# A change to a kernel

A Trainium2 kernel in raw Bass. Each change is traced through the code before it is run; then its result is given, and at the end why.

## The inputs

From the reference program:

~~~python
kernel_name = 'mk_seq_preln_d1_jaxref_r4_45ac32'
~~~

The reference program's inputs, by name, type and shape:

~~~text
L0_attn_x: float32 [2, 2048, 256]
L0_attn_W_B: float32 [16, 256]
L0_attn_W_C: float32 [16, 256]
L0_attn_W_dt1: float32 [64, 256]
L0_attn_W_dt2: float32 [256, 64]
L0_attn_b_dt2: float32 [256]
L0_attn_log_A: float32 [256, 16]
L0_attn_D_skip: float32 [256]
L0_ffn_Wr: float32 [256, 8]
L0_ffn_br: float32 [8]
L0_ffn_W1: float32 [8, 256, 1024]
L0_ffn_b1: float32 [8, 1024]
L0_ffn_W2: float32 [8, 1024, 256]
L0_ffn_b2: float32 [8, 256]
~~~

## The kernel

This version passes the check below. Parts that the changes do not touch are left out, as marked.

~~~python
from contextlib import ExitStack
from itertools import accumulate
import numpy as np
import concourse.bass as bass
from concourse import mybir
F32 = mybir.dt.float32
BF16 = mybir.dt.bfloat16
U32 = mybir.dt.uint32
ALU = mybir.AluOpType
ACT = mybir.ActivationFunctionType
AX = mybir.AxisListType
P = 128
B, T, D = 2, 2048, 256
N = 16
R = 64
E, H = 8, 1024
ROWS = B * T
TC = 512
NC = T // TC
NQ = B * NC
TI = TC // P
KD = D // P
KH = H // P
# ... lines 24 to 28 left out
NT = NQ * TI
KEPT = [m // N % NC < NC - 1 for m in range(N * NQ)]
KEPT_POOL = [0, *accumulate(k and POOLED[KD * m] for m, k in enumerate(KEPT))]
KEPT_VECTOR = [0, *accumulate(k and not POOLED[KD * m] for m, k in enumerate(KEPT))]
POOL_PAIRS = [m for m in range(N * NQ) if POOLED[KD * m]]
HALF = P // 2
# ... lines 35 to 49 stand in the diff
    OFF[_name] = (_at, _at + _w)
    _at += _w
SW = _at
FIRST = ("xn0", "xn1", "bcd", "dt2_0", "brow", "dt2_1", "vlast")
FIRST_BANK = (1, 0, 1, 0, 1, 1, 0)
# ... lines 55 to 57 left out
def hops(q):
    if q + 1 < NQ:
        at = {1: ("cbt", q), 3: ("xn0", q + 1), 4: ("xn1", q + 1), 5: ("bcd", q + 1), 6: ("brow", q + 1),
# ... lines 61 to 65 left out
    else:
        at = {1: ("cbt", q), 3: ("u01", q), 4: ("u23", q), 6: ("lists", 0), 8: ("xnr0", q - 1), 9: ("xnr1", q - 1),
# ... lines 68 to 70 left out
HOP, BANK, BEFORE, READ = {}, {}, {}, {}
# ... lines 72 to 93 left out
def wait(eng, sem, value):
    if not (isinstance(value, int) and value <= 0):
        eng.wait_ge(sem, value)
# ... lines 97 to 108 left out
def wait_alone(eng, sem, value, met):
    value = value if isinstance(value, int) else eng.to_reg(value)
    eng.wait_ge(met, 1)
    eng.wait_ge(sem, value)
# ... lines 113 to 123 stand in the diff
            return ctx.enter_context(nc.sbuf_tensor(name, shape, dt))
        def ps(name, shape):
            return ctx.enter_context(nc.psum_tensor(name, shape, F32))
        def sem(name):
            return ctx.enter_context(nc.semaphore(name))
# ... lines 129 to 131 left out
        lists = nc.dram_tensor("lists", [E * ROWS, 1], F32, kind="Internal").ap()
        c_rows = nc.dram_tensor("c_rows", [2, N, TC], F32, kind="Internal").ap()
        sm = sb("sm", [P, SW])
        def col(name, a=0, b=None):
            lo, hi = OFF[name]
            return sm[:, lo + a:(hi if b is None else lo + b)]
        ident = col("ident")
        w1_sb = sb("w1_sb", [P, KD, E * H])
        w2_sb = sb("w2_sb", [P, E * KH * D])
        b2_sb = sb("b2_sb", [P, E * D])
# ... lines 142 to 146 left out
        def x_ahead(q):
            half, at = divmod((q - 1) * TI * D, E * H)
# ... lines 149 to 178 left out
        tail = sb("tail", [P, TI * D])
# ... lines 180 to 186 left out
        row = sb("row", [P, TI, 2 * D])
# ... lines 188 to 210 left out
        hT = [dts[0][:, :], dts[1][:, :]]
        xT = [z[0][:, 0:D], z[0][:, D:2 * D]]
        w1c = [[xnTs[:, :], xins[0][:, :]], [xins[1][:, :], Csbs[:, 0:H]]]
        yo = [CbX[:, i * D:(i + 1) * D] for i in range(4)]
        mrow = [bcds[:, :], mag[:, 0:2 * D], mag[:, 2 * D:4 * D], Csbs[:, H:H + 2 * D]]
        b1c = [sb(f"b1c{i}", [P, KH]) for i in range(4)]
        gcol = [sb(f"gcol{i}", [P, 1], U32) for i in range(4)]
        ocol = [sb(f"ocol{i}", [P, 1], U32) for i in range(4)]
        cum = col("tri", 0, E + 1)
        ntile = col("tri", 16, 16 + E)
        ntok = col("tri", 24, 24 + E)
        early = col("tri", 120, 120 + E)
        red = col("tri", 32, 33)
# ... lines 224 to 236 stand in the diff
        YY = ps("YY", [P, 1024])
        def spot(name, q):
            return (misc[0][:, :], misc[1][:, :], YY[:, 512:1024])[BANK[name, q]]
        def unit(m):
# ... lines 241 to 244 left out
        hps = [WW[:, 0:1024], WW[:, 1024:2048]]
        xTps = YY[:, 0:D]
        yps = misc
# ... lines 248 to 259 left out
        s_pconst = sem("gpsimd_constants_built")
# ... lines 261 to 296 left out
        s_far = sem("far_filled")
        s_init = sem("lists_started")
        s_store = sem("token_rows_stored")
        s_scat = sem("tokens_listed")
        s_lists = sem("lists_loaded")
        s_ids = sem("lists_turned_kept")
        s_tab = sem("table_steps")
        s_first = sem("first_table_ready")
        s_gcol = sem("gather_index_copied")
        s_row = [sem(f"rows_gathered{i}") for i in range(4)]
        s_b1 = sem("b1_copied")
        s_xTp = sem("xT_transposed")
# ... lines 309 to 314 stand in the diff
        s_ys = sem("output_steps")
        s_yo = sem("output_ready")
        s_out = [sem(f"output_scattered{i}") for i in range(4)]
        block = ctx.enter_context(nc.Block())
        read_by = {"free": s_free, "freev": s_freev, "dt": s_dt, "lg": s_lg, "slot": s_slot,
                   "ids": s_ids, "xT": s_xT}
        def wait_read(eng, name, q):
            which, count = READ[name, q]
            eng.wait_ge(read_by[which], count)
        @block.sync
        def _(eng):
# ... lines 326 to 328 left out
            def store_rows(q):
                eng.wait_ge(s_xn2, q + 1)
                eng.dma_start(token_rows[q * TC:(q + 1) * TC, :].rearrange("(i p) d -> p i d", p=P),
                              row[:, :, :]).then_inc(s_store, 16)
            load_x(0)
            eng.dma_start(sm[:, :], small).then_inc(s_small, 16)
# ... lines 335 to 337 left out
            def spread_C(m):
# ... lines 339 to 341 left out
                if m >= NB:
                    wait(eng, s_hc, vector_before(last_use(m - NB) + 1))
                    wait(eng, s_Cs, pool_before(last_use(m - NB) + 1))
# ... lines 345 to 361 left out
            def load_weights(i):
                if i == 0:
                    eng.wait_ge(s_varx, 1)
                if i < KD * E:
                    h, e = i % KD, i // KD
                    eng.dma_start(w1_sb[:, h, e * H:(e + 1) * H], w1[:, h, e * H:(e + 1) * H]).then_inc(s_w, 16)
                else:
                    a = (i - KD * E) * H
                    eng.dma_start(w2_sb[:, a:a + H], w2[:, a:a + H]).then_inc(s_w2a, 16)
            def load_lists(i):
                eng.wait_ge(s_scat, 16 * TI * (BATCHES[0][1], NQ)[i])
                if i:
                    wait_read(eng, "lists", i - 1)
                eng.dma_start(lists_in.rearrange("p (a c) -> p a c", c=P),
                              lists.rearrange("(a p c) o -> p a (c o)", p=P, c=P)).then_inc(s_lists, 16)
            def refill(i):
                a = ring_at + i * TC
                eng.dma_start(w2_sb[:, a:a + TC], w2[:, a:a + TC]).then_inc(s_w2b, 16)
            def refill_rings():
                end = ITEMS * NQ
                for g in range(end - 2 * NHC, end + 4):
                    if g == end - 2:
                        eng.wait_ge(s_wv, end)
                        eng.dma_start(b2_sb[:, 0:band_at], b2[:, 0:band_at]).then_inc(s_b2, 16)
# ... lines 386 to 388 left out
                    if g < end and place(g)[2]:
                        c = place(g)[0] * N + place(g)[1]
                        if c + NB >= N * NQ and CT + c % NB < RINGS:
                            wait(eng, s_hc, vector_before(g + 1))
                            wait(eng, s_Cs, pool_before(g + 1))
# ... lines 394 to 400 left out
            eng.wait_ge(s_far, 1)
            eng.dma_start(lists.rearrange("(p c) o -> p (c o)", p=P), farf).then_inc(s_init, 16)
# ... lines 403 to 405 left out
            eng.dma_start(b2_sb[:, band_at:], b2[:, band_at:]).then_inc(s_b2, 16)
# ... lines 407 to 415 left out
        def _(eng):
            eng.memset(mhalf[:, :], -0.5).then_inc(s_pconst, 1)
            eng.memset(eps[:, :], EPS).then_inc(s_pconst, 1)
            eng.memset(zero[:, :], 0.0).then_inc(s_pconst, 1)
# ... lines 420 to 426 stand in the diff
                eng.wait_ge(s_var[which], count)
                wait(eng, (s_xn, s_xn2)[which], count - 1)
                eng.tensor_tensor(ve[which][:, :], mv[which][:, :, 1], eps[:, :], ALU.add)
                eng.tensor_tensor(nm[which][:, :], zero[:, 0:1].to_broadcast([P, TI]), mv[which][:, :, 0],
                                  ALU.subtract).then_inc(s_eps, 1)
# ... lines 432 to 439 left out
            def start_ahead():
                eng.wait_ge(s_varx, 1)
                eng.tensor_tensor(vex[:, :], mvx[:, :, 1], eps[:, 0:1].to_broadcast([P, AH]), ALU.add)
                eng.tensor_tensor(nmx[:, :], zero[:, 0:1].to_broadcast([P, AH]), mvx[:, :, 0],
                                  ALU.subtract).then_inc(s_eps, 1)
# ... lines 445 to 463 left out
            def make_band(pair):
                q, p = divmod(pair, N // 2)
                wait_read(eng, "brow", q)
                wait(eng, s_wv, 4 * (pair - NR + 1))
                eng.tensor_tensor(bands[pair % NR].rearrange("p i (t s) -> p i t s", s=2),
                                  col("band").unsqueeze(1).unsqueeze(3).to_broadcast([P, TI, HALF + 1, 2]),
                                  brow[q % B][:, :, N + 2 * p:N + 2 * p + 2].unsqueeze(2)
                                  .to_broadcast([P, TI, HALF + 1, 2]), ALU.mult).then_inc(s_R, 1)
            def keep_h(m):
# ... lines 473 to 475 left out
                eng.tensor_tensor(hlast[q % B][:, h * N + n:h * N + n + 2], last_of_pair(m),
                                  vlast[q % B][:, h * N + n:h * N + n + 2], ALU.subtract).then_inc(s_hl, 1)
            def make_hc(g):
# ... lines 479 to 481 left out
                wait(eng, s_y, g - NHC + 1)
                eng.tensor_tensor(hc[g % NHC], hb_of(g), Csb[i % NCS][:, :], ALU.mult).then_inc(s_hcp, 1)
            def enlist(batch, tiles):
                wait_alone(eng, s_slot, batch + 1, s_pconst)
                for k in tiles:
                    eng.indirect_dma_start(
                        out=lists, out_offset=bass.IndirectOffsetOnAxis(ap=slotu[:, k:k + 1], axis=0),
                        in_=col("tok0", k, k + 1), in_offset=None).then_inc(s_scat, 16)
# ... lines 490 to 513 left out
                    if last and 8 <= n < 11:
                        gather(n - 8, n - 8, 0)
                        b1_copy(n - 8, n - 8)
            def gather(t, u, r):
                if isinstance(t, int) and t in (0, SURE):
# ... lines 519 to 535 stand in the diff
                eng.indirect_dma_start(
                    out=outrows, out_offset=bass.IndirectOffsetOnAxis(ap=ocol[u][:, :], axis=0),
                    in_=yo[u], in_offset=None,
                    bounds_check=ROWS - 1, oob_is_err=False).then_inc(s_out[u], 16)
            rstd(0, 1)
            eng.tensor_tensor(sg0[:, :], ve[0][:, :], rs[0][:, :], ALU.mult).then_inc(s_sg, 1)
# ... lines 542 to 549 left out
            def step(t, u, r):
                if not (isinstance(t, int) and t + 3 >= MT):
                    gather(t + 3, (u + 3) % 4, r + (u + 3) // 4)
                    b1_copy(t + 3, (u + 3) % 4)
                if isinstance(t, int) and t == 0:
                    rstd(1, NQ)
                if isinstance(t, int) and t < 3:
                    if t == 0:
                        eng.wait_ge(s_lists, 16)
                    enlist(1, range(16 + 4 * t, 20 + 4 * t))
                put(t, u)
                if isinstance(t, int) and t == 2:
                    enlist(2, range(28, NT))
            expert_tiles(eng, step)
            for u in range(4):
                eng.wait_ge(s_out[u], 16 * ((MT - u + 3) // 4))
        @block.scalar
        def _(eng):
            eng.preload_act_table_set("natural_log_exp_and_others")
            eng.wait_ge(s_small, 16)
            eng.activation(negA[:, :], col("logA"), ACT.Exp).then_inc(s_Ae, 1)
            def evac(name, q):
# ... lines 572 to 575 left out
                elif name == "bcd":
                    wait(eng, s_crow, 16 * q)
# ... lines 578 to 594 left out
            def soft_log(q, h):
                part = slice(h * TC, (h + 1) * TC)
                eng.wait_ge(s_pms, KD * q + h + 1)
                eng.activation(mag[:, part], mag[:, part], ACT.Ln, bias=1.0).then_inc(s_pm, 1)
            def norm1(q, tiles, rs, nm):
# ... lines 600 to 602 left out
                if TI - 1 in tiles:
                    ins.then_inc(s_xn, 1)
            def norm2(q, tiles):
# ... lines 606 to 610 left out
                if TI - 1 in tiles:
                    ins.then_inc(s_xn2, 1)
            def copy_C(g):
# ... lines 614 to 616 left out
                wait(eng, s_hcp, i - NCS + 1)
                eng.activation(Csb[i % NCS][:, :], Cb[m % NB], ACT.Copy, scale=invA[:, h * N + n:h * N + n + 1])\
                   .then_inc(s_Cs, 1)
            def exp_a(g):
# ... lines 621 to 625 left out
                wait(eng, s_h, g - NA + 1)
# ... lines 627 to 660 left out
            for name in FIRST:
                evac(name, 0)
                if name == "brow":
                    eng.wait_ge(s_skip, 1)
                    for h in range(KD):
                        ins = eng.activation(table_of_u[0:N, h * P:(h + 1) * P], bank[0][0:N, h * P:(h + 1) * P],
                                             ACT.Copy, scale=-1.0)
                    ins.then_inc(s_skip, 1)
# ... lines 669 to 679 left out
            eng.wait_ge(s_ids, 1)
            eng.wait_ge(s_w, 16 * KD * E)
            eng.wait_ge(s_wv, ITEMS * (NQ - 1))
            e0 = eng.value_load(tile_eu[0:1, 0:1], min_val=0, max_val=E - 1)
            for h in range(KD):
                ins = eng.activation(w1c[0][h], w1_sb[:, h, bass.ds(e0 * H, H)], ACT.Copy)
            ins.then_inc(s_w1c0, 1)
            eng.preload_act_table_set("gelu_and_others")
# ... lines 688 to 693 stand in the diff
                    g = eng.activation(hT[u % 2][:, j * P:(j + 1) * P], hps[u % 2][:, j * P:(j + 1) * P],
                                       ACT.Gelu, bias=b1c[u][:, j:j + 1])
                g.then_inc(s_g, 1)
            def step(t, u, r):
                gelus(t, u)
                if isinstance(t, int) and t == 1:
                    norm2(NQ - 1, range(TI))
                    for name in ("xnr0", "xnr1"):
                        evac(name, NQ - 1)
                if isinstance(t, int) and t == 2:
                    softmax_exp(NQ - 1)
                    eng.preload_act_table_set("gelu_and_others")
            expert_tiles(eng, step)
        @block.tensor
        def _(eng):
            def fill(name, q):
                b, to, before = q % B, spot(name, q), BEFORE[name, q]
# ... lines 711 to 716 left out
                if name in ("xn0", "xn1"):
# ... lines 718 to 721 left out
                    for i in range(TI):
                        mm = eng.transpose(to[:, i * P:(i + 1) * P], xin[b][:, i, h * P:(h + 1) * P], ident)
# ... lines 724 to 743 left out
                elif name == "cbt":
                    eng.wait_ge(s_cb, 2 * q + 1)
                    for i in range(TI):
                        mm = eng.transpose(to[0:N + 1, i * P:(i + 1) * P], cbrow[:, i, :], ident)
                elif name in ("u01", "u23"):
                    wait_read(eng, "cbt", q)
                    for i in range(2):
                        k = i + (2 if name == "u23" else 0)
                        mm = eng.matmul(to[:, i * D:(i + 1) * D], cbt[:, k * P:(k + 1) * P],
                                        table_of_u[0:N + 1, :], start=True, stop=True)
                elif name in ("xnr0", "xnr1"):
                    h = int(name[-1])
                    eng.wait_ge(s_xn2, q + 1)
                    for i in range(TI):
                        mm = eng.transpose(to[:, i * P:(i + 1) * P], row[:, i, h * P:(h + 1) * P], ident)
                elif name == "route":
                    wait_read(eng, "xnr1", q)
                    for i in range(TI):
                        for h in range(KD):
                            mm = eng.matmul(to[:, i * E:(i + 1) * E], xnrT[h][:, i * P:(i + 1) * P],
                                            col("wr", h * E, (h + 1) * E), start=(h == 0), stop=(h == KD - 1))
                elif name == "rank":
# ... lines 766 to 768 left out
                    totals = to[:, 128:128 + (tiles + 1) * E].rearrange("p (e i) -> p i e", i=tiles + 1)
                    eng.wait_ge(s_oh, batch + 1)
                    eng.matmul(to[:, 0:tiles * E], tri_bf[:, :], chosen, start=True, stop=True)
                    mm = eng.matmul(totals[:, 1:, :], ones_bf[:, :], onehot[:, 0:tiles, :], start=True, stop=True)
                elif name == "lists":
# ... lines 774 to 779 stand in the diff
                        for h in range(KD):
                            mm = eng.transpose(to[:, t * D + h * P:t * D + (h + 1) * P], mrow[t][:, h * P:(h + 1) * P],
                                               ident)
                mm.then_inc(s_full, 1)
            def make_w(m, part):
                if m >= N * NQ:
                    return
                pair, h = divmod(m, 2)
                x_rows, band, to = xin[m // N % B], bands[pair % NR], unit(m)
                def product(r, k, at=0, width=BAND, start=False):
                    rows = slice(HALF * r, HALF * r + HALF)
                    a = 2 * (P * k + HALF * r) + at
                    return eng.matmul(to[:, a:a + width], x_rows[rows, k, h * P:(h + 1) * P],
                                      band[rows, k, at:at + width], start=start, stop=not start, skip_group_check=True)
                if part == 0:
                    if h == 0:
                        eng.wait_ge(s_R, pair + 1)
                    if m >= 2:
                        if pooled(2 * m - 4):
                            eng.wait_ge(s_h, 2 * m - 2)
                        else:
                            eng.wait_ge(s_hc, vector_before(2 * m - 2))
                    product(0, 0, start=True)
                    product(1, 2, start=True)
                    product(0, 1)
                    product(1, 3, width=2 * HALF)
                    product(1, 1, at=2 * HALF, width=2).then_inc(s_wf, 1)
                else:
                    eng.wait_ge(s_wf, m + 1)
                    product(0, 2)
                    product(1, 0)
                    product(0, 3)
                    product(1, 1, width=2 * HALF).then_inc(s_wv, 2)
            def add_y(g):
                if g < 0:
                    return
                q, _, h = place(g)
                j = g % ITEMS
                if pooled(g):
                    eng.wait_ge(s_hcp, pool_before(g) + 1)
                else:
                    eng.wait_ge(s_hc, vector_before(g) + 1)
                if j == 0:
                    wait(eng, s_z, 2 * q)
                for i in range(TI):
                    at = i * D + h * P
                    mm = eng.matmul(YY[:, at:at + P], hc[g % NHC][:, i * P:(i + 1) * P], ident, is_transpose=True,
                                    start=(j == 0 and i % 2 == 0), stop=(j == ITEMS - 1), skip_group_check=True)
                mm.then_inc(s_y, 1)
            def emit(q):
# ... lines 830 to 841 stand in the diff
            for i in range(24):
                r = 64 * (i % 2)
                eng.matmul(bank[i % 2][:, 0:BAND], zeros[r:r + 64, 0:P], zeros[r:r + 64, 0:BAND], start=True, stop=True)
            eng.wait_ge(s_small, 16)
            eng.wait_ge(s_ones, 1)
            for name in FIRST[:-1]:
                fill(name, 0)
                if name == "xn1":
                    eng.wait_ge(s_const, 1)
                    for h in range(KD):
                        mm = eng.transpose(bank[0][0:N, h * P:(h + 1) * P], invA[:, h * N:(h + 1) * N], ident)
                    mm.then_inc(s_skip, 1)
# ... lines 854 to 860 left out
            def turn_x(t, u, r):
# ... lines 862 to 864 left out
                wait(eng, s_xT, t)
                for h in range(KD):
                    mm = eng.transpose(xTps[:, h * P:(h + 1) * P], mrow[u][:, h * P:(h + 1) * P], ident)
                mm.then_inc(s_xTp, 1)
            def hidden(t, u):
                if isinstance(t, int) and t < 2:
                    for g in range(ITEMS * NQ - NW + 2 * t, ITEMS * NQ - NW + 2 * t + 2):
                        if pooled(g):
# ... lines 873 to 887 stand in the diff
                        mm.then_inc(s_hps, 1)
            def outputs(t, u):
                if isinstance(t, int) and t == 0:
                    eng.wait_ge(s_w2a, 16 * 4)
# ... lines 892 to 900 stand in the diff
                                    start=(j == 0), stop=(j == KH - 1))
                mm.then_inc(s_yp, 1)
            hidden(0, 0)
            for g in range(ITEMS * NQ - 4, ITEMS * NQ):
                add_y(g)
            def step(t, u, r):
                if not (isinstance(t, int) and t + 1 >= MT):
                    hidden(t + 1, (u + 1) % 4)
                if not (isinstance(t, int) and t + 2 >= MT):
                    turn_x(t + 2, (u + 2) % 4, r + (u + 2) // 4)
                if isinstance(t, int) and t == 1:
                    fill("xnr1", NQ - 1)
                outputs(t, u)
                if isinstance(t, int) and t == 0:
                    fill("xnr0", NQ - 1)
                if isinstance(t, int) and t == 1:
                    fill("route", NQ - 1)
                if isinstance(t, int) and t == 2:
                    fill("rank", NQ - 1)
                if isinstance(t, int) and t == 4:
                    fill("lists", 1)
            expert_tiles(eng, step)
        @block.vector
        def _(eng):
            own = {"ln": 0, "rt": 0, "tab": 0}
            sems = {"ln": s_ln, "rt": s_rt, "tab": s_tab}
            def done(ins, kind):
                ins.then_inc(sems[kind], 1)
                own[kind] += 1
                eng.wait_ge(sems[kind], own[kind])
# ... lines 931 to 933 left out
            def aggregate(which, count):
                wait(eng, (s_xn, s_xn2)[which], count)
# ... lines 936 to 938 left out
                ins.then_inc(s_var[which], 1)
# ... lines 940 to 950 left out
            ins.then_inc(s_xnv, 1)
            eng.wait_ge(s_small, 16)
            eng.wait_ge(s_Ae, 1)
            done(eng.tensor_scalar(negA[:, :], negA[:, :], -1.0, None, ALU.mult), "tab")
            done(eng.tensor_scalar(invA[:, :], negA[:, :], 1e-8, None, ALU.add), "tab")
            eng.reciprocal(invA[:, :], invA[:, :]).then_inc(s_const, 1)
            eng.tensor_copy(tri_bf[:, :], col("tri")).then_inc(s_const, 1)
# ... lines 958 to 1040 left out
                less8 = col("e_less8").unsqueeze(1).to_broadcast([P, tiles, E])
# ... lines 1042 to 1079 left out
            def first_table(step):
                part = misc[1]
                cnt, full, room = part[:, 0:E], part[:, 8:8 + E], early[:, :]
                te, tc = part[:, 24:24 + SURE], part[:, 40:40 + SURE]
                over = part[:, 64:64 + E * LEVELS].rearrange("p (e j) -> p e j", j=LEVELS)
                past = part[:, 256:256 + SURE * E].rearrange("p (k e) -> p k e", e=E)
                kth = col("tile_no", 0, SURE)
# ... lines 1087 to 1090 left out
                    done(eng.tensor_copy(cnt, run[0][:, :, LEVELS]), "tab")
                    done(eng.tensor_tensor(cnt, cnt, col("e_base"), ALU.subtract), "tab")
# ... lines 1093 to 1096 left out
                    done(eng.tensor_reduce(full, over, AX.X, ALU.add), "tab")
# ... lines 1098 to 1100 left out
                    done(eng.tensor_scalar(room, full, -1.0, float(CAP), ALU.mult, ALU.add), "tab")
                elif step == 2:
                    done(eng.tensor_copy(tc, kth), "tab")
                    done(eng.tensor_tensor(past, over_k(cum[:, 1:E + 1]), tc.unsqueeze(2).to_broadcast([P, SURE, E]),
                                           ALU.is_le), "tab")
                    done(eng.tensor_reduce(te, past, AX.X, ALU.add), "tab")
                elif step == 3:
                    done(eng.tensor_tensor(past, past, over_k(room), ALU.mult), "tab")
                    done(eng.tensor_reduce(tc, past, AX.X, ALU.add), "tab")
# ... lines 1110 to 1121 stand in the diff
                def between(j, gap):
                    if not first:
                        if (j, gap) in ((4, 1), (5, 1)):
                            finish_rows(q - 1, j - 4)
                        if (j, gap) in ((6, 1), (7, 1)):
# ... lines 1127 to 1145 left out
                    if last and (j, gap) == (28, 1):
                        eng.wait_ge(s_full, HOP["turn", 0] + 1)
                        eng.tensor_copy(z[0][:, :], spot("turn", 0)).then_inc(s_xT, 2)
# ... lines 1149 to 1166 left out
            for k in range(AH):
                ins = eng.bn_aggr(mvx[:, k, :], stx[:, k * 6:(k + 1) * 6])
            ins.then_inc(s_varx, 1)
            eng.wait_ge(s_pconst, 6)
            eng.wait_ge(s_init, 16)
            eng.wait_ge(s_const, 2)
            for h in range(KD):
# ... lines 1174 to 1185 stand in the diff
                eng.tensor_copy(xT[u % 2], xTps).then_inc(s_xT, 1)
            eng.wait_ge(s_w, 16 * KD * E)
            eng.wait_ge(s_wv, ITEMS * NQ)
            eng.wait_ge(s_hcp, POOL_BEFORE[-1])
            copy_W1(1, 1)
            place_tokens(1)
            q = NQ - 1
            for i in range(2):
                finish_rows(q, i)
            for i in range(2):
# ... lines 1196 to 1204 stand in the diff
                done(eng.tensor_scalar(cum[:, :], cum[:, :], float(SURE), None, ALU.min), "tab")
# ... lines 1206 to 1221 stand in the diff
                done(eng.tensor_tensor(g2, over_k(cum[:, 1:E + 1]), kth.unsqueeze(2).to_broadcast([P, left, E]),
                                       ALU.is_le), "tab")
                done(eng.tensor_reduce(te, g2, AX.X, ALU.add), "tab")
# ... lines 1225 to 1239 stand in the diff
                if not (isinstance(t, int) and t + 2 >= MT):
                    copy_W1(t + 2, (u + 2) % 4)
                    if isinstance(t, int) and t == 2:
# ... lines 1243 to 1258 stand in the diff
    from concourse.bass_utils import run_bass_kernel_spmd
    a = {k.removeprefix("L0_"): np.asarray(v) for k, v in inputs.items()}
    def halves(w):
        return w.reshape(KD, P, -1).transpose(1, 0, 2).reshape(P, -1)
    f = np.float32
    one = np.arange(P)
# ... lines 1265 to 1272 left out
    parts = dict(
        ident=np.eye(P, dtype=f), logA=halves(a["attn_log_A"]),
        wr=halves(a["ffn_Wr"]),
        wcd=halves(np.concatenate([a["attn_W_C"], a["attn_W_B"], a["attn_W_dt1"]]).T), wdt2=wdt2, skip=skip, band=band,
        last=(one == P - 1).astype(f)[:, None],
        b1=a["ffn_b1"].reshape(E, KH, P).transpose(2, 0, 1).reshape(P, -1),
        tri=(one[:, None] < one[None, :]).astype(f),
        e_less8=np.tile(np.arange(E, dtype=f) - E, (P, 1)),
        e_base=np.tile(np.arange(E, dtype=f) * ROWS, (P, 1)),
# ... lines 1282 to 1288 stand in the diff
        "x_in": np.ascontiguousarray(a["attn_x"]),
        "small_in": np.ascontiguousarray(np.concatenate(list(parts.values()), axis=1)),
        "w1_in": np.ascontiguousarray(
            a["ffn_W1"].reshape(E, KD, P, H).transpose(2, 1, 0, 3).reshape(P, KD, E * H)),
        "w2_in": np.ascontiguousarray(
            a["ffn_W2"].reshape(E, KH, P, D).transpose(2, 0, 1, 3).reshape(P, E * KH * D)),
        "b2_in": np.ascontiguousarray(np.tile(a["ffn_b2"].reshape(1, -1), (P, 1))),
# ... lines 1296 to 1303 left out
~~~

## The check

Each version is built for the chip and then run in the instruction-level simulator with its race detector on. The run must end, and the outputs must be finite and agree with the reference within bounds. A version can fail by a data race, a semaphore race, a deadlock, NaN or inf, wrong values, a read of memory that it has not written, or a refusal by the build. The simulator fills memory that was never written with NaN and refuses most reads of bytes that still belong to an earlier tile.

## Change 1, to the kernel above

~~~diff
--- before.py
+++ after.py
@@ -35,15 +35,20 @@
 BAND = 2 * (HALF + 1)
 NR, NA, NH, NHC, NCS, NW, NB = 3, 4, 8, 8, 3, 4, 6
 CBD = 2 * N + R
-MT = ROWS // P + E - 1
+FULL = ROWS // P
+SPLIT = (27, 29, 31, 33)
+MT = FULL + len(SPLIT)
+ENTRIES = FULL + 2 * len(SPLIT)
 SURE = -(-(BATCHES[0][1] * TC - E * (P - 1)) // P)
 HEAD = 12
+LOOPED = 24
 LEVELS = BATCHES[0][1] * TI
 CAP = ROWS // P
+FAR_A, FAR_B = E * CAP, 2 * E * CAP + 1
 FAR = 1.0e6
 EPS = 1e-5
 SMALL = dict(ident=P, logA=KD * N, wr=KD * E, wcd=KD * CBD, wdt2=D, skip=D, band=HALF + 1, last=1,
-             b1=E * KH, tri=P, e_less8=E, e_base=E, tok0=NT, j128=32, tile_no=MT, br=E)
+             b1=E * KH, tri=P, e_less8=E, e_base=E, tok0=NT, j128=32, tile_no=ENTRIES - SURE, turned=2 * len(SPLIT), br=E)
 OFF = {}
 _at = 0
 for _name, _w in SMALL.items():
@@ -113,11 +118,22 @@
 def expert_tiles(eng, step):
     for t in range(HEAD):
         step(t, t % 4, t // 4)
-    with eng.Fori(HEAD // 4, MT // 4) as r:
+    with eng.Fori(HEAD // 4, LOOPED // 4) as r:
         for u in range(4):
             step(4 * r + u, u, r)
-    for u in range(MT % 4):
-        step(MT - MT % 4 + u, u, MT // 4)
+    for t in range(LOOPED, MT):
+        step(t, t % 4, t // 4)
+def split(t):
+    return isinstance(t, int) and t in SPLIT
+def entry(t, half=0):
+    if not isinstance(t, int):
+        return t
+    past = sum(x < t for x in SPLIT)
+    return FULL + 2 * past + half if split(t) else t - past
+def w1_use(t):
+    return t + sum(x < t for x in SPLIT) if isinstance(t, int) else t
+W1_DONE = [2 * t + 2 if n == 1 else 2 * t + 1 + half
+           for t in range(MT) for n in (1 + (t in SPLIT),) for half in range(n)]
 def build(nc, x, small, w1, w2, b2, out):
     with ExitStack() as ctx:
         def sb(name, shape, dt=F32):
@@ -224,13 +240,23 @@
         zeros = tail[:, 0:BAND]
         big = tail[:, 0:TC]
         big2 = tail[:, TC:2 * TC]
-        tile_e = col("tri", 40, 40 + MT)
-        tile_c = col("tri", 80, 80 + MT)
-        tile_eu = sb("tile_eu", [P, MT], U32)
-        tile_cu = sb("tile_cu", [P, MT], U32)
-        lists_in = z[1][:, 0:E * CAP]
+        tile_e = col("tri", 40, 40 + ENTRIES - SURE)
+        tile_c = col("tri", 80, 80 + ENTRIES - SURE)
+        tile_eu = sb("tile_eu", [P, ENTRIES], U32)
+        tile_cu = sb("tile_cu", [P, ENTRIES], U32)
+        b1d = [sb(f"b1d{i}", [P, KH]) for i in range(len(SPLIT))]
+        gsp = [sb(f"gsp{i}", [P, 1], U32) for i in range(len(SPLIT))]
+        w2c = row[:, :, :].rearrange("p i d -> p (i d)")
+        def hps_half(u, half, j):
+            at = 512 * half + HALF * j
+            return hps[u % 2][:, at:at + HALF]
+        pairs = tail[:, 256:256 + E]
+        ones = tail[:, 264:264 + E]
+        odd_at = tail[:, 272:272 + E + 1]
+        odd_step = tail[:, 288:288 + E + 1]
+        lists_in = z[1][:, HALF:HALF + E * CAP]
         farf = z[1][:, E * CAP:2 * E * CAP]
-        ids = sb("ids", [P, E * CAP + 1], U32)
+        ids = sb("ids", [P, FAR_B + 1], U32)
         WW = ps("WW", [P, NW * 512])
         bank = [WW[:, i * 512:(i + 1) * 512] for i in range(NW)]
         misc = [ps(f"misc{i}", [P, 512]) for i in range(2)]
@@ -309,6 +335,8 @@
         s_xT = sem("xT_copied")
         s_w1c0 = sem("w1_of_first_tile_copied")
         s_w1c = sem("w1_copied")
+        s_gsp = sem("split_indices_ready")
+        s_w2c = sem("w2_of_half_copied")
         s_hps = sem("hidden_product")
         s_g = sem("gelu_done")
         s_yp = sem("output_product")
@@ -420,7 +448,7 @@
             eng.memset(ones_bf[:, :], 1.0).then_inc(s_pconst, 1)
             eng.memset(zeros, 0.0).then_inc(s_pconst, 1)
             eng.memset(cbrow[:, :, N:N + 1], 1.0).then_inc(s_pconst, 1)
-            eng.memset(farf, FAR).then_inc(s_far, 1)
+            eng.memset(z[1][:, :], FAR).then_inc(s_far, 1)
             eng.wait_ge(s_pconst, 6)
             own = {"n": 0}
             def rstd(which, count):
@@ -519,17 +547,25 @@
                     eng.wait_ge(s_ids, 1 if t == 0 else 2)
                     eng.wait_ge(s_store, 16 * (BATCHES[0][1] if t == 0 else NQ))
                 listed = BATCHES[0][1] * TC if isinstance(t, int) and t < SURE else ROWS
-                c = eng.value_load(tile_cu[0:1, bass.ds(t, 1)], min_val=0, max_val=E * CAP)
-                wait(eng, s_yo, t - 3)
-                eng.tensor_copy(gcol[u][:, :], ids[:, bass.ds(c, 1)]).then_inc(s_gcol, 1)
-                wait_alone(eng, s_gcol, t + 1, s_pconst)
+                if split(t):
+                    index = gsp[SPLIT.index(t)]
+                    wait_alone(eng, s_gsp, 1, s_pconst)
+                else:
+                    index = gcol[u]
+                    c = eng.value_load(tile_cu[0:1, bass.ds(entry(t), 1)], min_val=0, max_val=FAR_A)
+                    wait(eng, s_yo, t - 3)
+                    eng.tensor_copy(index[:, :], ids[:, bass.ds(c, 1)]).then_inc(s_gcol, 1)
+                    wait_alone(eng, s_gcol, entry(t) + 1, s_pconst)
                 eng.indirect_dma_start(
                     out=mrow[u], out_offset=None, in_=token_rows[0:listed, :],
-                    in_offset=bass.IndirectOffsetOnAxis(ap=gcol[u][:, :], axis=0),
+                    in_offset=bass.IndirectOffsetOnAxis(ap=index[:, :], axis=0),
                     bounds_check=listed - 1, oob_is_err=False).then_inc(s_row[u], 16)
             def b1_copy(t, u):
                 wait(eng, s_g, t - 3)
-                e = eng.value_load(tile_eu[0:1, bass.ds(t, 1)], min_val=0, max_val=E - 1)
+                if split(t):
+                    e = eng.value_load(tile_eu[0:1, bass.ds(entry(t, 1), 1)], min_val=0, max_val=E - 1)
+                    eng.tensor_copy(b1d[SPLIT.index(t)][:, :], sm[:, bass.ds(e * KH + OFF["b1"][0], KH)])
+                e = eng.value_load(tile_eu[0:1, bass.ds(entry(t), 1)], min_val=0, max_val=E - 1)
                 eng.tensor_copy(b1c[u][:, :], sm[:, bass.ds(e * KH + OFF["b1"][0], KH)]).then_inc(s_b1, 1)
             def put(t, u):
                 wait_alone(eng, s_yo, t + 1, s_pconst)
@@ -688,6 +724,14 @@
             def gelus(t, u):
                 eng.wait_ge(s_b1, t + 1)
                 wait(eng, s_yp, t - 1)
+                if split(t):
+                    for half, bias in enumerate((b1c[u], b1d[SPLIT.index(t)])):
+                        eng.wait_ge(s_hps, 2 * t + half + 1)
+                        for j in range(KH):
+                            at = slice(j * P + HALF * half, j * P + HALF * half + HALF)
+                            g = eng.activation(hT[u % 2][:, at], hps_half(u, half, j), ACT.Gelu, bias=bias[:, j:j + 1])
+                    g.then_inc(s_g, 1)
+                    return
                 for j in range(KH):
                     if j % 4 == 0:
                         eng.wait_ge(s_hps, 2 * t + j // 4 + 1)
@@ -774,6 +818,10 @@
                     eng.wait_ge(s_lists, 16 * (q + 1))
                     for i in range(E * CAP // P):
                         mm = eng.transpose(to[:, i * P:(i + 1) * P], lists_in[:, i * P:(i + 1) * P], ident)
+                    if q:
+                        for i in range(E * CAP // P):
+                            at = E * CAP + i * P
+                            mm = eng.transpose(to[:, at:at + P], z[1][:, i * P:(i + 1) * P], ident)
                 elif name == "turn":
                     for t in range(2):
                         eng.wait_ge(s_row[t], 16)
@@ -830,12 +878,12 @@
                 at = hops(q)
                 for n in range(N):
                     m = N * q + n
-                    make_w(m + 2, 0)
-                    add_y(KD * m - 4)
-                    make_w(m + 2, 1)
-                    add_y(KD * m - 3)
                     if n in at:
                         fill(*at[n])
+                    make_w(m + 2, 0)
+                    make_w(m + 2, 1)
+                    add_y(KD * m - 4)
+                    add_y(KD * m - 3)
             eng.wait_ge(s_pconst, 6)
             for i in range(80):
                 eng.matmul(bank[1][:, 0:P], ones_bf[:, :], ones_bf[:, :], start=True, stop=True)
@@ -873,15 +921,27 @@
                             eng.wait_ge(s_h, g + 1)
                         else:
                             eng.wait_ge(s_hc, vector_before(g) + 1)
+                use = w1_use(t)
+                parity = use % 2 if isinstance(t, int) else u % 2
                 if isinstance(t, int) and t == 0:
                     eng.wait_ge(s_w1c0, 1)
                 else:
-                    eng.wait_ge(s_w1c, t)
+                    eng.wait_ge(s_w1c, use)
                 eng.wait_ge(s_xT, t + 1)
                 wait(eng, s_g, t - 1)
+                if split(t):
+                    for half in range(2):
+                        eng.wait_ge(s_w1c, use + half)
+                        for j in range(KH):
+                            for h in range(KD):
+                                b = h * P + HALF * half
+                                mm = eng.matmul(hps_half(u, half, j), w1c[(use + half) % 2][h][:, j * P:(j + 1) * P],
+                                                xT[u % 2][:, b:b + HALF], start=(h == 0), stop=(h == KD - 1))
+                        mm.then_inc(s_hps, 1)
+                    return
                 for j in range(KH):
                     for h in range(KD):
-                        mm = eng.matmul(hps[u % 2][:, j * P:(j + 1) * P], w1c[u % 2][h][:, j * P:(j + 1) * P],
+                        mm = eng.matmul(hps[u % 2][:, j * P:(j + 1) * P], w1c[parity][h][:, j * P:(j + 1) * P],
                                         xT[u % 2][:, h * P:(h + 1) * P],
                                         start=(h == 0), stop=(h == KD - 1))
                     if j % 4 == 3:
@@ -892,9 +952,21 @@
                     eng.wait_ge(s_w2b, 16 * RINGS)
                 if isinstance(t, int) and t == 1:
                     wait_read(eng, "rank", NQ - 2)
-                e = eng.value_load(tile_eu[0:1, bass.ds(t, 1)], min_val=0, max_val=E - 1)
+                e = eng.value_load(tile_eu[0:1, bass.ds(entry(t), 1)], min_val=0, max_val=E - 1)
+                if split(t):
+                    eng.wait_ge(s_w2c, SPLIT.index(t) + 1)
                 eng.wait_ge(s_g, t + 1)
                 wait(eng, s_ys, t - 1)
+                if split(t):
+                    for j in range(KH):
+                        for half, w2_cols in enumerate((w2_sb[:, bass.ds(e * KH * D + j * D, D)],
+                                                        w2c[:, j * D:(j + 1) * D])):
+                            rows = slice(HALF * half, HALF * half + HALF)
+                            a = j * P + HALF * half
+                            mm = eng.matmul(yps[u % 2][rows, 0:D], hT[u % 2][:, a:a + HALF], w2_cols,
+                                            start=(j == 0), stop=(j == KH - 1), skip_group_check=True)
+                    mm.then_inc(s_yp, 1)
+                    return
                 for j in range(KH):
                     mm = eng.matmul(yps[u % 2][:, 0:D], hT[u % 2][:, j * P:(j + 1) * P],
                                     w2_sb[:, bass.ds(e * KH * D + j * D, D)],
@@ -1110,12 +1182,15 @@
                     done(eng.memset(red[:, 0:1], FAR), "tab")
                 else:
                     done(eng.tensor_copy(tile_eu[:, 0:SURE], te), "tab")
-                    done(eng.tensor_copy(ids[:, E * CAP:E * CAP + 1], red[:, 0:1]), "tab")
+                    done(eng.tensor_copy(ids[:, FAR_A:FAR_A + 1], red[:, 0:1]), "tab")
+                    done(eng.tensor_copy(ids[:, FAR_B:FAR_B + 1], red[:, 0:1]), "tab")
                     eng.tensor_tensor(tile_cu[:, 0:SURE], tc, kth, ALU.add).then_inc(s_first, 1)
             def keep_ids(i):
                 eng.wait_ge(s_full, HOP["lists", i] + 1)
                 if i:
                     eng.wait_ge(s_gcol, SURE)
+                if i:
+                    eng.tensor_copy(ids[HALF:P, FAR_A + 1:FAR_B], spot("lists", i)[HALF:P, E * CAP:2 * E * CAP])
                 eng.tensor_copy(ids[:, 0:E * CAP], spot("lists", i)[:, 0:E * CAP]).then_inc(s_ids, 1)
             def emit(q):
                 first, last = q == 0, q == NQ - 1
@@ -1174,12 +1249,27 @@
                 dt_add(0, h)
             for q in range(NQ):
                 emit(q)
-            def copy_W1(t, u):
-                wait(eng, s_hps, 2 * t - 2)
-                e = eng.value_load(tile_eu[0:1, bass.ds(t, 1)], min_val=0, max_val=E - 1)
+            def copy_W1(t, u, half=0):
+                if isinstance(t, int):
+                    use = w1_use(t) + half
+                    to = w1c[use % 2]
+                    wait(eng, s_hps, W1_DONE[use - 2] if use > 1 else 0)
+                else:
+                    to = w1c[u % 2]
+                    eng.wait_ge(s_hps, 2 * t - 2)
+                e = eng.value_load(tile_eu[0:1, bass.ds(entry(t, half), 1)], min_val=0, max_val=E - 1)
                 for h in range(KD):
-                    c = eng.tensor_copy(w1c[u % 2][h], w1_sb[:, h, bass.ds(e * H, H)])
+                    c = eng.tensor_copy(to[h], w1_sb[:, h, bass.ds(e * H, H)])
                 c.then_inc(s_w1c, 1)
+            def copy_W2(t):
+                i = SPLIT.index(t)
+                if i:
+                    eng.wait_ge(s_yp, SPLIT[i - 1] + 1)
+                else:
+                    eng.wait_ge(s_store, 16 * NQ)
+                    wait_read(eng, "xnr1", NQ - 1)
+                e = eng.value_load(tile_eu[0:1, bass.ds(entry(t, 1), 1)], min_val=0, max_val=E - 1)
+                eng.tensor_copy(w2c, w2_sb[:, bass.ds(e * KH * D, KH * D)]).then_inc(s_w2c, 1)
             def copy_xT(t, u):
                 eng.wait_ge(s_xTp, t - 1)
                 wait(eng, s_hps, 2 * t - 2)
@@ -1196,9 +1286,9 @@
                 ln2_stats(i, q)
             aggregate(1, q)
             def last_table():
-                left = MT - SURE
+                left = ENTRIES - SURE
                 cnt, ntile, mine = ntok[:, :], col("tri", 16, 16 + E), early[:, :]
-                kth = col("tile_no", 0, left)
+                kth = col("tile_no")
                 te, tc = tile_e[:, 0:left], tile_c[:, 0:left]
                 def over_k(ap):
                     return ap.unsqueeze(1).to_broadcast([P, left, E])
@@ -1206,16 +1296,16 @@
                 done(eng.tensor_tensor(mine, cum[:, 1:E + 1], cum[:, 0:E], ALU.subtract), "tab")
                 done(eng.tensor_tensor(cnt, run[-1][:, :, TI], col("e_base"), ALU.subtract), "tab")
                 g1 = big[:, 0:E * 32].rearrange("p (e j) -> p e j", j=32)
-                done(eng.tensor_tensor(g1, cnt.unsqueeze(2).to_broadcast([P, E, 32]),
-                                       col("j128").unsqueeze(1).to_broadcast([P, E, 32]), ALU.is_gt), "tab")
-                done(eng.tensor_reduce(ntile, g1, AX.X, ALU.add), "tab")
-                done(eng.tensor_tensor(ntile, ntile, mine, ALU.subtract), "tab")
-                done(eng.memset(z[1][:, 257:257 + E], 1.0), "tab")
-                done(eng.tensor_tensor_scan(cum[:, 1:E + 1], z[1][:, 257:257 + E], ntile, 0.0, ALU.mult, ALU.add),
+                done(eng.scalar_tensor_tensor(g1, cnt.unsqueeze(2).to_broadcast([P, E, 32]), float(-HALF),
+                                              col("j128").unsqueeze(1).to_broadcast([P, E, 32]), ALU.add, ALU.is_gt),
                      "tab")
-                done(eng.tensor_tensor(ntile, ntile, mine, ALU.add), "tab")
-                done(eng.tensor_tensor(ntile[:, 0:E - 1], mine[:, 1:E], ntile[:, 0:E - 1], ALU.subtract), "tab")
-                done(eng.tensor_scalar(ntile[:, E - 1:E], ntile[:, E - 1:E], -1.0, None, ALU.mult), "tab")
+                done(eng.tensor_reduce(pairs, g1, AX.X, ALU.add), "tab")
+                done(eng.tensor_tensor(ntile, pairs, mine, ALU.subtract), "tab")
+                done(eng.memset(ones, 1.0), "tab")
+                done(eng.tensor_tensor_scan(cum[:, 1:E + 1], ones, ntile, 0.0, ALU.mult, ALU.add),
+                     "tab")
+                done(eng.tensor_tensor(ntile[:, 0:E - 1], mine[:, 1:E], pairs[:, 0:E - 1], ALU.subtract), "tab")
+                done(eng.tensor_scalar(ntile[:, E - 1:E], pairs[:, E - 1:E], -1.0, None, ALU.mult), "tab")
                 done(eng.tensor_scalar(ntile, ntile, float(CAP), None, ALU.add), "tab")
                 g2 = big[:, 0:left * E].rearrange("p (k e) -> p k e", e=E)
                 g3 = big2[:, 0:left * E].rearrange("p (k e) -> p k e", e=E)
@@ -1225,15 +1315,62 @@
                 done(eng.tensor_tensor(g3, g2, over_k(ntile), ALU.mult), "tab")
                 done(eng.tensor_reduce(tc, g3, AX.X, ALU.add), "tab")
                 done(eng.scalar_tensor_tensor(tc, tc, early[:, 0:1], kth, ALU.add, ALU.add), "tab")
-                done(eng.tensor_scalar(tile_cu[:, SURE:], tc, float(E * CAP), None, ALU.min), "tab")
-                done(eng.tensor_scalar(tile_eu[:, SURE:], te, float(E - 1), None, ALU.min), "tab")
+                done(eng.tensor_scalar(tile_cu[:, SURE:FULL], tc[:, 0:FULL - SURE], float(FAR_A), None, ALU.min), "tab")
+                done(eng.tensor_scalar(tile_eu[:, SURE:FULL], te[:, 0:FULL - SURE], float(E - 1), None, ALU.min), "tab")
+            def halves_table():
+                slots = 2 * len(SPLIT)
+                cnt = ntok[:, :]
+                te, tc = tile_e[:, FULL - SURE:ENTRIES - SURE], tile_c[:, FULL - SURE:ENTRIES - SURE]
+                over, index = tail[:, 304:305], tail[:, 312:312 + slots]
+                oe, oc = tail[:, 320:320 + slots], tail[:, 328:328 + slots]
+                turned = tail[:, 336:336 + slots]
+                g1 = big[:, 0:E * 32].rearrange("p (e j) -> p e j", j=32)
+                g4 = big2[:, 0:slots * (E + 1)].rearrange("p (k e) -> p k e", e=E + 1)
+                g5 = big2[:, 128:128 + slots * (E + 1)].rearrange("p (k e) -> p k e", e=E + 1)
+                done(eng.tensor_tensor(g1, cnt.unsqueeze(2).to_broadcast([P, E, 32]),
+                                       col("j128").unsqueeze(1).to_broadcast([P, E, 32]), ALU.is_gt), "tab")
+                done(eng.tensor_reduce(oe, g1, AX.X, ALU.add), "tab")
+                done(eng.tensor_tensor(oe, oe, pairs, ALU.subtract), "tab")
+                done(eng.memset(odd_at[:, 0:1], 0.0), "tab")
+                done(eng.tensor_tensor_scan(odd_at[:, 1:E + 1], ones, oe, 0.0, ALU.mult, ALU.add), "tab")
+                done(eng.tensor_scalar(over, cum[:, E:E + 1], float(SURE - FULL), 0.0, ALU.add, ALU.max), "tab")
+                done(eng.scalar_tensor_tensor(index, over.to_broadcast([P, slots]), -2.0, col("tile_no", 0, slots),
+                                              ALU.mult, ALU.add), "tab")
+                done(eng.tensor_copy(odd_step[:, 0:1], pairs[:, 0:1]), "tab")
+                done(eng.tensor_tensor(odd_step[:, 1:E], pairs[:, 1:E], pairs[:, 0:E - 1], ALU.subtract), "tab")
+                done(eng.tensor_scalar(odd_step[:, E:E + 1], pairs[:, E - 1:E], -1.0, None, ALU.mult), "tab")
+                done(eng.tensor_scalar(odd_step[:, 1:E + 1], odd_step[:, 1:E + 1], float(CAP), None, ALU.add), "tab")
+                done(eng.tensor_tensor(g4, odd_at.unsqueeze(1).to_broadcast([P, slots, E + 1]),
+                                       index.unsqueeze(2).to_broadcast([P, slots, E + 1]), ALU.is_le), "tab")
+                done(eng.tensor_reduce(oe, g4[:, :, 1:E + 1], AX.X, ALU.add), "tab")
+                done(eng.tensor_tensor(g5, g4, odd_step.unsqueeze(1).to_broadcast([P, slots, E + 1]), ALU.mult), "tab")
+                done(eng.tensor_reduce(oc, g5, AX.X, ALU.add), "tab")
+                done(eng.tensor_tensor(turned, g4[:, :, 0], col("turned"), ALU.mult), "tab")
+                done(eng.tensor_tensor(oc, oc, turned, ALU.add), "tab")
+                done(eng.scalar_tensor_tensor(tc, te, float(E), tc, ALU.is_lt, ALU.mult), "tab")
+                done(eng.scalar_tensor_tensor(te, te, float(E), te, ALU.is_lt, ALU.mult), "tab")
+                done(eng.tensor_tensor(tile_cu[:, FULL:], tc, oc, ALU.add), "tab")
+                done(eng.scalar_tensor_tensor(tile_eu[:, FULL:], oe, float(E - 1), te, ALU.min, ALU.add), "tab")
+            def split_indices():
+                eng.wait_ge(s_ids, 2)
+                for i, t in enumerate(SPLIT):
+                    for half, rows in enumerate((slice(0, HALF), slice(HALF, P))):
+                        c = eng.value_load(tile_cu[0:1, bass.ds(entry(t, half), 1)], min_val=0, max_val=FAR_B)
+                        ins = eng.tensor_copy(gsp[i][rows, :], ids[rows, bass.ds(c, 1)])
+                ins.then_inc(s_gsp, 1)
             def finish(t, u, r):
-                e = eng.value_load(tile_eu[0:1, bass.ds(t, 1)], min_val=0, max_val=E - 1)
+                e = eng.value_load(tile_eu[0:1, bass.ds(entry(t), 1)], min_val=0, max_val=E - 1)
                 wait(eng, s_out[u], 16 * r)
-                eng.tensor_copy(ocol[u][:, :], gcol[u][:, :])
+                eng.tensor_copy(ocol[u][:, :], (gsp[SPLIT.index(t)] if split(t) else gcol[u])[:, :])
                 eng.wait_ge(s_yp, t + 1)
-                eng.tensor_tensor(yo[u], yps[u % 2][:, 0:D], b2_sb[:, bass.ds(e * D, D)], ALU.add)\
-                   .then_inc(s_ys, 1)
+                if split(t):
+                    eng.tensor_tensor(yo[u][0:HALF, :], yps[u % 2][0:HALF, 0:D], b2_sb[0:HALF, bass.ds(e * D, D)], ALU.add)
+                    e = eng.value_load(tile_eu[0:1, bass.ds(entry(t, 1), 1)], min_val=0, max_val=E - 1)
+                    eng.tensor_tensor(yo[u][HALF:P, :], yps[u % 2][HALF:P, 0:D], b2_sb[HALF:P, bass.ds(e * D, D)], ALU.add)\
+                       .then_inc(s_ys, 1)
+                else:
+                    eng.tensor_tensor(yo[u], yps[u % 2][:, 0:D], b2_sb[:, bass.ds(e * D, D)], ALU.add)\
+                       .then_inc(s_ys, 1)
                 eng.wait_ge(s_ys, t + 1)
                 eng.tensor_tensor(yo[u], yo[u], mrow[u][:, D:2 * D], ALU.add).then_inc(s_yo, 1)
             def step(t, u, r):
@@ -1243,16 +1380,24 @@
                         for part in range(4):
                             choose(2, part)
                     copy_xT(t + 2, (u + 2) % 4)
+                    if split(t + 2):
+                        copy_W1(t + 2, (u + 2) % 4, 1)
                 if isinstance(t, int) and t == 0:
                     eng.wait_ge(s_b2, 16 * 2)
                 finish(t, u, r)
+                if split(t + 2):
+                    copy_W2(t + 2)
                 if isinstance(t, int) and t == 1:
                     logits(NQ - 1)
                 if isinstance(t, int) and t == 2:
                     place_tokens(2)
                     last_table()
+                if isinstance(t, int) and t == 3:
+                    halves_table()
                 if isinstance(t, int) and t == 4:
                     keep_ids(1)
+                if isinstance(t, int) and t == 5:
+                    split_indices()
             expert_tiles(eng, step)
 def kernel(**inputs):
     import concourse.bacc as bacc
@@ -1282,7 +1427,9 @@
         tok0=(np.arange(NQ)[None, :, None] * TC + np.arange(TI)[None, None, :] * P
               + one[:, None, None]).reshape(P, -1).astype(f),
         j128=np.tile(np.arange(32, dtype=f) * P, (P, 1)),
-        tile_no=np.tile(np.arange(MT, dtype=f), (P, 1)),
+        tile_no=np.tile(np.concatenate([np.arange(FULL - SURE), FULL - SURE + np.arange(2 * len(SPLIT)) // 2])
+                        .astype(f), (P, 1)),
+        turned=np.tile((np.arange(2 * len(SPLIT)) % 2 * (FAR_A + 1)).astype(f), (P, 1)),
         br=np.tile(a["ffn_br"], (P, 1)))
     assert list(parts) == list(SMALL)
     arrays = {
~~~

### Trace

1. Hunks in order.
   - Constants: SPLIT=(27,29,31,33), MT=36, ENTRIES=40, LOOPED=24, FAR_A=256, FAR_B=513; `tile_no` and new `turned` columns.
   - `expert_tiles`: 12 head tiles, Fori over t=12..23, straight t=24..35. New helpers `split`, `entry`, `w1_use`, `W1_DONE`.
   - Buffers: `b1d`, `gsp`, `w2c` (alias of `row`), `hps_half`, scratch in `tail`; `lists_in` moved to z[1][:,64:320]; `ids` 514 wide. Semaphores `s_gsp`, `s_w2c`.
   - GpSimd: memset of all of z[1]; gather and b1_copy for split tiles.
   - ScalarE: split gelus. TensorE: extra list transposes, reordered `emit`, split hidden and outputs.
   - VectorE: FAR columns, turned ids, copy_W1, copy_W2, last_table, halves_table, split_indices, finish. Host: constants.

2. Widths. The enlist ranges put tiles 0..15 in batch 0, so BATCHES[0][1]=4 and SURE=ceil((2048-1016)/128)=9. Then left=31. Host `tile_no` is arange(23) plus 8 values 23,23,...,26,26, which is 31, equal to SMALL. tile_e occupies tri 40:71, tile_c 80:111, early 120:128, with no overlap. In tail, g1 is 0:256, g2 0:248, pairs 256:264, ones 264:272, odd_at 272:281, odd_step 288:297, over 304, index 312:320, oe 320:328, oc 328:336, turned 336:344, big2 from 512. Apart from g1 and g2, which are used one after the other, these are disjoint.

3. Turned lists. `lists_in[p, a*128+c]` holds list position a*16384+128p+c. The extra transpose of z[1][:, i*128:(i+1)*128] puts z[1][p, i*128+c] on partition c. For c>=64 this is lists_in column i*128+(c-64), so partition 64+c' of turned column k holds entry c' of column k. `ids[HALF:P, FAR_A + 1:FAR_B]` is 256 wide, as is the source. Does the transpose read unwritten bytes in columns 0:64? `eng.memset(z[1][:, :], FAR)` wrote them, and they are only sent to partitions that are not kept.

4. last_table. pairs counts j with cnt-64 > 128j, so a remainder over 64 makes a full tile. A step over expert e adds 32-pairs[e]+mine[e+1]; past all experts the column is at least 256 and `float(FAR_A)` clamps it. The old ones at z[1][:,257:] would now lie in lists_in, but they moved to tail.

5. halves_table. oe=ceil(cnt/128)-pairs is 1 for remainders 1..64. `over` is max(cum[E]-23,0), the excess of full tiles. Slots below 2*over have negative index: g4 is all zero, oe=oc=turned=0, and te/tc supply the full tile's column to both halves. Other slots lose te/tc through `is_lt` and take oc=32e+pairs[e]; odd slots add 257. Past the end oc=256, or 513 when turned, both FAR columns written by first_table. Can eight slots run out? With k excess tiles and m odd remainders, 128k is at most 63(8-m), hence 2k+m is at most 8. It fits. tile_eu stays at most 7.

6. Are the half tables used before ready? VectorE writes them at steps 2 and 3 with `done`, then keep_ids(1) at step 4 raises s_ids to 2. GpSimd waits for 2 at t=9. split_indices waits s_ids 2, then writes gsp; half 0 reads partitions 0:64 of columns at most 256, half 1 partitions 64:128 up to 513. The unwritten area (partitions 0:64, 257:513) is never addressed.

7. The split gather drops `wait(eng, s_yo, t - 3)`. Does it overwrite mrow[u] early? gather(27) is in step 24; before it put(23) did `wait_alone(eng, s_yo, t + 1, s_pconst)` with value 24, the same 24 the dropped wait would ask. gather(29), (31), (33) follow put(25), (27), (29) similarly. That suspicion fails. For s_gcol, t=28 waits entry+1=28, and 0..26 plus 28 is 28 increments.

8. W1 rotation. Uses: t=26→26, 27→27,28, 28→29, 29→30,31, ..., 35→39. W1_DONE[25]=52, [26]=54, [27]=55, [28]=56, [29]=58. Vector step 25: use 27 waits 52 (hidden 25), use 28 waits 54 (hidden 26, first in TensorE step 25, needing s_w1c 26 from vector step 24). Step 26: use 29 waits 55, half 0 of tile 27, which has both copies from step 25. Step 27: use 31 waits 58, hidden(28), needing use 29 from step 26. No cycle. Loop trips: t=12 copies tile 14 with wait 26, parity u%2; t=23 copies 25, and every t+2, t+3 stays below 27.

9. Split hidden and gelu: half 0 fills bank 0 (8*64=512 columns), half 1 bank 1, one s_hps each, so still 2 per tile. ScalarE reads a bank only after its increment. b1d is written before b1c on the same Pool cores; the s_b1 increment needs every core through its second copy, so the first has finished.

10. Split outputs: M=64 at output partitions 0 and 64, interleaved groups in one bank. The Trainium skill's PSUM page scopes `first_mm` to the quadrants written, so the two starts do not clear each other; both have K=128, so they are column tiles, which that page allows in one bank. The last matmul's increment is sound since matmuls complete in order.

11. w2c over row: row is 4*512=2048 floats, equal to KH*D. copy_W2(27) waits `s_store, 16 * NQ` and the read of xnr1, covering the DMA reads and TensorE reads. W2 loads reach VectorE through TensorE's waits and s_yp. Reuse at 29 waits s_yp 28, already reached by finish(27).

12. finish: all operands of the second add start at partition 64; only b2 is an SBUF input. Both adds precede the s_ys wait. The last s_out waits are 16*9 for each u, matching 36 tiles.

13. emit order. Before the fill at n, units up to m+1 exist and s_y is 2m-4, so eight hc buffers admit items up to 2m+3. A fill would hang if it needed VectorE past j=2n+3; xnr0 at n=8 allows 19, while finish_rows(q-1) runs at j=4,5. Exact hop waits are left out. Part 1 directly after part 0 brings opposite row tiles to the same banks; `eng.wait_ge(s_wf, m + 1)` keeps them apart.

14. Remaining places: the bank of ("lists",1) is left out; its width is now 512 of a 512-column spot. Earlier users of z[1][:,0:256] before s_far and of z[1][:,256:320] near load_lists(0) are also unseen. Growth in SBUF is about 1.2 KB per partition; the total cannot be formed.

15. Weighing: no printed line yields a fault. The riskiest new access is the gather into mrow[u] without its own s_yo wait, closed by put's `wait_alone(eng, s_yo, t + 1, s_pconst)`. Residual risk is the moved fill (a hang), unseen z[1] neighbours, or space. The forecast is a pass.

Verdict before the run: it passes the check (chance of passing: 78 in 100).

### Result

The version passed the check. It also gave the right result on a Trainium2 chip.

## Why change 1 passed

A near version failed with a data race:

~~~text
RaceCondition: Serialization hazard (Pool instruction with Q7 core 4 reading SBUF partitions 64-79 then Pool instruction with Q7 core 0 reading SBUF partitions 64-79): the earlier instruction is Pool instruction #567 and engine Pool is only synchronized with Pool instructions through #565 when the current instruction issues; two Q7 cores both reading, or both writing, the same 16 SBUF partitions at the same time can corrupt data and hang the Pool engine (seen on trn2 hardware). Make the Pool engine wait for the earlier instruction's completion before it issues the current one.
Earlier instruction:
[cut]
~~~

From that version to this one (the hunks that bear on the fault; 2 others are left out):

~~~diff
--- before.py
+++ after.py
@@ -246,5 +246,9 @@
         tile_cu = sb("tile_cu", [P, ENTRIES], U32)
         b1d = [sb(f"b1d{i}", [P, KH]) for i in range(len(SPLIT))]
+        gsp = [sb(f"gsp{i}", [P, 1], U32) for i in range(len(SPLIT))]
         w2c = row[:, :, :].rearrange("p i d -> p (i d)")
+        def hps_half(u, half, j):
+            at = 512 * half + HALF * j
+            return hps[u % 2][:, at:at + HALF]
         pairs = tail[:, 256:256 + E]
         ones = tail[:, 264:264 + E]
@@ -332,4 +336,5 @@
         s_w1c0 = sem("w1_of_first_tile_copied")
         s_w1c = sem("w1_copied")
+        s_gsp = sem("split_indices_ready")
         s_w2c = sem("w2_of_half_copied")
         s_hps = sem("hidden_product")
@@ -543,16 +548,16 @@
                     eng.wait_ge(s_store, 16 * (BATCHES[0][1] if t == 0 else NQ))
                 listed = BATCHES[0][1] * TC if isinstance(t, int) and t < SURE else ROWS
-                c = eng.value_load(tile_cu[0:1, bass.ds(entry(t), 1)], min_val=0, max_val=FAR_B)
-                wait(eng, s_yo, t - 3)
                 if split(t):
-                    eng.tensor_copy(gcol[u][0:HALF, :], ids[0:HALF, bass.ds(c, 1)])
-                    c = eng.value_load(tile_cu[0:1, bass.ds(entry(t, 1), 1)], min_val=0, max_val=FAR_B)
-                    eng.tensor_copy(gcol[u][HALF:P, :], ids[HALF:P, bass.ds(c, 1)]).then_inc(s_gcol, 1)
+                    index = gsp[SPLIT.index(t)]
+                    wait_alone(eng, s_gsp, 1, s_pconst)
                 else:
-                    eng.tensor_copy(gcol[u][:, :], ids[:, bass.ds(c, 1)]).then_inc(s_gcol, 1)
-                wait_alone(eng, s_gcol, t + 1, s_pconst)
+                    index = gcol[u]
+                    c = eng.value_load(tile_cu[0:1, bass.ds(entry(t), 1)], min_val=0, max_val=FAR_A)
+                    wait(eng, s_yo, t - 3)
+                    eng.tensor_copy(index[:, :], ids[:, bass.ds(c, 1)]).then_inc(s_gcol, 1)
+                    wait_alone(eng, s_gcol, entry(t) + 1, s_pconst)
                 eng.indirect_dma_start(
                     out=mrow[u], out_offset=None, in_=token_rows[0:listed, :],
-                    in_offset=bass.IndirectOffsetOnAxis(ap=gcol[u][:, :], axis=0),
+                    in_offset=bass.IndirectOffsetOnAxis(ap=index[:, :], axis=0),
                     bounds_check=listed - 1, oob_is_err=False).then_inc(s_row[u], 16)
             def b1_copy(t, u):
@@ -1347,8 +1352,15 @@
                 done(eng.tensor_tensor(tile_cu[:, FULL:], tc, oc, ALU.add), "tab")
                 done(eng.scalar_tensor_tensor(tile_eu[:, FULL:], oe, float(E - 1), te, ALU.min, ALU.add), "tab")
+            def split_indices():
+                eng.wait_ge(s_ids, 2)
+                for i, t in enumerate(SPLIT):
+                    for half, rows in enumerate((slice(0, HALF), slice(HALF, P))):
+                        c = eng.value_load(tile_cu[0:1, bass.ds(entry(t, half), 1)], min_val=0, max_val=FAR_B)
+                        ins = eng.tensor_copy(gsp[i][rows, :], ids[rows, bass.ds(c, 1)])
+                ins.then_inc(s_gsp, 1)
             def finish(t, u, r):
                 e = eng.value_load(tile_eu[0:1, bass.ds(entry(t), 1)], min_val=0, max_val=E - 1)
                 wait(eng, s_out[u], 16 * r)
-                eng.tensor_copy(ocol[u][:, :], gcol[u][:, :])
+                eng.tensor_copy(ocol[u][:, :], (gsp[SPLIT.index(t)] if split(t) else gcol[u])[:, :])
                 eng.wait_ge(s_yp, t + 1)
                 if split(t):
@@ -1385,4 +1397,6 @@
                 if isinstance(t, int) and t == 4:
                     keep_ids(1)
+                if isinstance(t, int) and t == 5:
+                    split_indices()
             expert_tiles(eng, step)
 def kernel(**inputs):
~~~

The weak spot is filling the split tiles' gather indices, whose two halves come from different `ids` columns. The near version did this on Pool: `eng.tensor_copy(gcol[u][HALF:P, :], ids[HALF:P, bass.ds(c, 1)])`. That operand starts at partition 64.

The rule comes from the message. In a Pool compute instruction the Q7 cores are counted from the operand's start partition, so core 0 reads partitions 64-79. An earlier Pool instruction starting at 0 reads them with core 4. Pool was synchronized only through #565, and #567 was still unordered.

The printed message does not name the lines. The later one is the `HALF:P` copy, the only printed Pool compute instruction whose operand starts at partition 64; #567 is likely a full-height copy such as the one in `b1_copy`.

Here VectorE builds the indices in `split_indices`: `ins = eng.tensor_copy(gsp[i][rows, :], ids[rows, bass.ds(c, 1)])`. Pool only waits, with `wait_alone(eng, s_gsp, 1, s_pconst)`, and gathers through `gsp`. The printed Pool copies that remain for the tiles (`gcol`, `b1d`, `b1c`) cover all 128 partitions from 0, so each core keeps its own 16.

`hps_half` was added too, and it gives each half one bank of `hps[u % 2]`; the near slices that it replaced are not printed. No shown run reports that as a fault.

The trace in hindsight. The forecast was right. Steps 6, 7 and 9 decided it in part: step 6 places `split_indices` on VectorE after `s_ids` reaches 2, step 7 recounts `s_gcol`, and step 9 closes the one-bank-per-half access. The trace never asks which Q7 core serves a Pool operand starting at partition 64, the near version's fault. Step 9 says "same Pool cores" for `b1d` and `b1c`, which holds because both start at 0. Steps 13 and 14 rested on left-out hop waits, the bank of `("lists", 1)`, earlier `z[1]` users and the space total. The pass settles those for the simulator, and the right result on the chip supports them there.

To carry over. When a change splits a tile into partition halves, check each half-height Pool compute instruction: its Q7 cores count from the operand's start partition, so it needs a completion wait or an explicit drain after any Pool instruction that read (or, for its output, wrote) the same partitions through other cores.
